# A change to a kernel

A Trainium2 kernel in raw Bass. Each change is traced through the code before it is run; then its result is given, and at the end why.

## The inputs

The reference program's inputs, by name, type and shape:

~~~text
x: float32 [16, 256, 256]
ctx_1024: float32 [16, 256, 256]
mask_BxSxS2_if1: int32 [16, 256, 256]
L0_attn_in_w: float32 [1024, 256]
L0_attn_conv_w: float32 [512, 1, 4]
L0_attn_conv_b: float32 [512]
L0_attn_xproj_w: float32 [48, 512]
L0_attn_dt_w: float32 [512, 16]
L0_attn_dt_b: float32 [512]
L0_attn_A_log: float32 [512, 16]
L0_attn_D: float32 [512]
L0_attn_out_w: float32 [256, 512]
L0_xattn_Wq: float32 [256, 256]
L0_xattn_bq: float32 [256]
L0_xattn_Wk: float32 [256, 256]
L0_xattn_bk: float32 [256]
L0_xattn_Wv: float32 [256, 256]
L0_xattn_bv: float32 [256]
L0_xattn_Wo: float32 [256, 256]
L0_xattn_bo: float32 [256]
L0_ffn_gate_w: float32 [7, 256]
L0_ffn_expert_bias: float32 [7]
L0_ffn_sw1: float32 [256, 256]
L0_ffn_sb1: float32 [256]
L0_ffn_sw2: float32 [256, 256]
L0_ffn_sb2: float32 [256]
L0_ffn_rw1: float32 [7, 256, 256]
L0_ffn_rb1: float32 [7, 256]
L0_ffn_rw2: float32 [7, 256, 256]
L0_ffn_rb2: float32 [7, 256]
L1_attn_wq: float32 [256, 1024]
L1_attn_wk_down: float32 [256, 64]
L1_attn_wv_down: float32 [256, 64]
L1_attn_wk_up: float32 [32, 128]
L1_attn_wv_up: float32 [32, 128]
L1_attn_wo: float32 [1024, 256]
L1_xattn_Wq: float32 [256, 256]
L1_xattn_bq: float32 [256]
L1_xattn_Wk: float32 [256, 256]
L1_xattn_bk: float32 [256]
L1_xattn_Wv: float32 [256, 256]
L1_xattn_bv: float32 [256]
L1_xattn_Wp: float32 [256, 256]
L1_xattn_bp: float32 [256]
L1_ffn_Wg: float32 [256, 8]
L1_ffn_W1: float32 [8, 256, 512]
L1_ffn_W2: float32 [8, 512, 256]
~~~

## The kernel

This version passes the check below. Parts that the changes do not touch are left out, as marked.

~~~python
from contextlib import ExitStack
import numpy as np
import concourse.bass as bass
from concourse import mybir
FP32 = mybir.dt.float32
BF16 = mybir.dt.bfloat16
F32R = mybir.dt.float32r
I32 = mybir.dt.int32
U32 = mybir.dt.uint32
ALU = mybir.AluOpType
ACT = mybir.ActivationFunctionType
AX = mybir.AxisListType
P = 128
BATCH, T, D = 16, 256, 256
TT = T // P
FT = D // P
DI = 512
DT = DI // P
NS = 16
RANK = 16
TAPS = 4
H, HD = 16, 16
GH, GKV, LAT, GHD = 8, 2, 32, 128
E0, E1, HID1 = 7, 8, 512
EPS = 1e-5
# ... lines 26 to 36 stand in the diff
    def __init__(self, eng, name, new_sem):
        self.eng, self.name, self.new_sem = eng, name, new_sem
        self.sems, self.count, self.seen = {}, {}, {}
        self.issued = 0
    def wait(self, after):
        for t in after:
            if t is None:
                continue
            sem, value, key = t
            if self.seen.get(key, 0) < value:
                self.eng.wait_ge(sem, value)
                self.seen[key] = value
    def step(self, stage, issue, after=()):
        self.wait(after)
        key = f"{self.name}_{stage}"
        if key not in self.sems:
            self.sems[key] = self.new_sem(key)
            self.count[key] = 0
        issue(self.eng).then_inc(self.sems[key], 1)
        self.count[key] += 1
        self.issued += 1
        return self.sems[key], self.count[key], key
    def all_steps(self):
        return [(self.sems[k], self.count[k], k) for k in self.sems]
class Dma:
    def __init__(self, engine, name, new_sem, turns):
        self.engine, self.name = engine, name
        self.sems = [new_sem(f"dma_{name}{i}") for i in range(turns)]
        self.count = [0] * turns
        self.at = 0
    def send(self, pairs, after=()):
        self.engine.wait(after)
        i = self.at % len(self.sems)
        self.at += 1
        for out, in_ in pairs:
            self.engine.eng.dma_start(out, in_).then_inc(self.sems[i], 16)
            self.count[i] += 16
        return self.sems[i], self.count[i], f"{self.name}{i}"
    def all_sent(self):
        return [(s, self.count[i], f"{self.name}{i}") for i, s in enumerate(self.sems) if self.count[i]]
# ... lines 77 to 87 left out
def by_clock(streams, ahead, pe):
    clock = 0.0
    start = [(-ahead[i], i) for i in range(len(streams))]
    while start:
        start.sort()
        at, i = start.pop(0)
# ... lines 94 to 96 left out
        clock += (pe.issued - issued) * PE_STEP
        if lag is not END:
            start.append((clock + (lag or YIELD_LAG) - ahead[i], i))
class Stream:
    def __init__(self, name):
        self.name = name
        self.normed = self.out = self.stored = None
class Bank:
    def __init__(self, tensor):
        self.t, self.free = tensor, None
def program(nc, a, out, scratch_q, scratch_o, scratch_v, scratch_x2, scratch_x2T, scratch_x, scratch_xT):
    ctx = ExitStack()
    phase = [ExitStack()]
    with ctx:
        def keep(name, shape, dt=FP32):
            return ctx.enter_context(nc.sbuf_tensor(name, shape, dt))
        def sb(name, shape, dt=FP32):
            return phase[0].enter_context(nc.sbuf_tensor(name, shape, dt))
        def new_sem(name):
            return ctx.enter_context(nc.semaphore(name))
        pe = Engine(nc.tensor, "pe", new_sem)
        dve = Engine(nc.vector, "dve", new_sem)
        act = Engine(nc.scalar, "act", new_sem)
        pool = Engine(nc.gpsimd, "pool", new_sem)
        sp = Engine(nc.sync, "sp", new_sem)
        ring = [Bank(ctx.enter_context(nc.psum_tensor(f"bank{i}", [P, 512], FP32))) for i in range(8)]
# ... lines 123 to 137 left out
        k_rows = lambda ap, k: ap.rearrange("(k p) n -> p k n", k=k)
        rows_of = lambda ap: ap.rearrange("(t p) d -> p t d", p=P)
        stats_of = lambda s: (sb("stats" + s, [P, TT, 6]), sb("mv" + s, [P, TT, 2]), sb("rstd" + s, [P, TT]))
        def routing_of(s):
# ... lines 142 to 144 left out
            return r + [pool.step("const", lambda e: e.memset(r[0][:, :, :], LOWEST))]
# ... lines 146 to 153 left out
        dma_w = {n: Dma(sp, "w_" + n, new_sem, 1) for n in ("const", "mamba", "x0", "route", "x1", "gqa", "fold")}
        ident_ready = dma_w["const"].send([(ident[:, :], a["ident"]), (iota[:, :], a["iota"])])
        const = pool.step("const", lambda e: e.memset(root[:, :], -0.5))
        in_w, l1 = weight("in_w", [P, FT, 2 * DI], k_rows(a["in_wT"], FT))
        conv_w, l2 = weight("conv_w", [P, DT, TAPS], k_rows(a["conv_w"], DT))
        conv_b, l3 = weight("conv_b", [P, DT], a["conv_b"])
        xproj, l4 = weight("xproj", [P, DT, 2 * NS + RANK], k_rows(a["xprojT"], DT))
        dt_w, l5 = weight("dt_w", [RANK, DI], a["dt_wT"])
        dt_b, l6 = weight("dt_b", [P, DT], a["dt_b"])
        A, l7 = weight("A_log", [P, DT, NS], k_rows(a["A_log"], DT))
        skip_w, l8 = weight("D", [P, DT], a["D"])
        out_w, l9 = weight("out_w", [P, DT, D], k_rows(a["out_wT"], DT))
        def attention_weights(layer):
            loads = []
            for m in "qkvo":
                xw[layer + m], l = weight(f"x{layer}{m}", [P, FT, D], k_rows(a[f"W{m}{layer}T"], FT))
# ... lines 170 to 177 left out
        xloads = attention_weights("0")
        head_block, l = weight("head_block", [H, D], a["head_block"])
        xloads.append(l)
        ones16 = sb("ones16", [P, H])
# ... lines 182 to 185 left out
        def layer_norm(s, bank, x_old, ready, y, yT, y_free):
# ... lines 187 to 197 left out
            k2 = pool.step(G, lambda e: e.tensor_tensor(rstd[:, :], rstd[:, :], root[:, :], ALU.pow), [k2, const])
# ... lines 199 to 201 left out
            yield NORM_LAG
            turned = ring.pop(0)
# ... lines 204 to 213 left out
        def mamba_stream(name):
# ... lines 215 to 218 left out
            s.x1 = x1 = sb("x1" + name, [P, TT, D])
            s.x1T = x1T = sb("x1T" + name, [P, FT, T])
            dma_x = Dma(sp, "x" + name, new_sem, 1)
            def load(b, after):
                return dma_x.send([(x_in[:, :, :], a["x"][b].rearrange("(t p) d -> p t d", p=P)),
                                   (xT_in[:, :, :], a["xT"][b].rearrange("(t p) d -> p t d", p=P))], after)
# ... lines 225 to 237 left out
            for t in (xx_pad, dA[0], dA[1]):
                edge = pool.step("const", lambda e: e.memset(t[:, :, 0:TAPS - 1], 0.0))
            def mamba(b, loaded, y_free):
                x, xT, G = x_in, xT_in, "mamba" + s.name
                for m in range(DT):
                    k = ring.pop(0)
                    for j in range(2):
                        for c in range(FT):
                            n0 = (2 * m + j) * P
                            t = pe.step(G, lambda e: e.matmul(k.t[:, j * T:(j + 1) * T], in_w[:, c, n0:n0 + P], xT[:, c, :],
                                                              start=c == 0, stop=c == FT - 1), [loaded, w_mamba, k.free])
# ... lines 249 to 271 left out
                k = ring.pop(0)
# ... lines 273 to 285 left out
                for m in range(2):
                    k = ring.pop(0)
# ... lines 288 to 304 left out
                t = act.step(G, lambda e: e.activation(delta[:, :, :], delta[:, :, :], ACT.Ln, bias=one[:, 0:1]), [t, const])
# ... lines 306 to 314 left out
                y_banks = [ring.pop(0), ring.pop(0)]
                decay, dbu, scanned, multiplied, summed_y, bank_of = {}, {}, {}, {}, {}, {}
                flat = lambda x: x[:, :, :].rearrange("p d t -> p (d t)")
                def spread(n):
                    k = bank_of[n] = ring.pop(0)
# ... lines 320 to 323 left out
                def inputs(n):
                    k = bank_of[n]
                    b_copied = act.step(G, lambda e: e.activation(b_all[n % 2][:, :], k.t[:, 0:T], ACT.Copy),
                                        [spread_done[n], dbu.get(n - 2)])
                    dbu[n] = pool.step(G, lambda e: e.tensor_tensor(
                        hs[n % 3][:, :, :], du[:, :, :], b_all[n % 2][:, :].unsqueeze(1).broadcast_to([P, DT, T]), ALU.mult),
                        [b_copied, du_ready, summed_y.get(n - 3, last_y[0])])
                    for d in range(DT):
                        decay[n] = act.step(G, lambda e: e.activation(dA[n % 2][:, d, 1:], delta[:, d, 1:], ACT.Exp,
                                                                      scale=A[:, d, n:n + 1]),
                                            [delta_ready, A_neg, edge, scanned.get(n - 2, last_scan[0])])
# ... lines 335 to 345 left out
                for n in range(NS):
# ... lines 347 to 361 left out
                    yield SCAN_LAG
                sum_state(NS - 1)
                yield
                scanning.pop()
# ... lines 366 to 375 left out
                k = ring.pop(0)
# ... lines 377 to 383 left out
                yield from layer_norm(s, k, x[:, :, :], [t2, loaded], x1, x1T, y_free())
                s.out = s.normed
            conv_read, last_scan, last_y = [], [None], [None]
            s.run, s.load = mamba, load
            return s
        def project(G, w, src, ready):
            k = ring.pop(0)
            for f in range(FT):
                for c in range(FT):
                    t = pe.step(G, lambda e: e.matmul(k.t[:, f * T:(f + 1) * T], w[:, c, f * P:(f + 1) * P], src[:, c, :],
                                                      start=c == 0, stop=c == FT - 1), ready + [k.free])
            return k, t
        def project_tokens(G, w, src, ready):
            k = ring.pop(0)
# ... lines 398 to 402 left out
        class Softmax:
            def __init__(self, name, split=True):
                self.split = split
                self.nmax = sb("nmax" + name, [P, TT, H])
                self.sums = sb("sums" + name, [P, TT, H])
                self.nlse = sb("nlse" + name, [P, TT, H])
                self.lseT = sb("lseT" + name, [H, T])
                self.probs = [sb(f"probs{name}{i}", [P, TT, T]) for i in range(3)]
                self.probs_read = {}
                if split:
                    self.lse3 = sb("lse3" + name, [96, T], BF16)
                    self.lse_mid = sb("lse_mid" + name, [H, T], BF16)
                    self.zeroed = pool.step("const", lambda e: e.memset(self.lse3[:, :], 0.0))
            def finish(self, G, heads, t, also=None):
# ... lines 417 to 420 left out
                yield LSE_LAG
                k = ring.pop(0)
# ... lines 423 to 437 left out
                yield SPLIT_LAG
                return t
        class Packer:
            def __init__(self, name, slot, raw="raw"):
                self.proj = sb("proj" + name, [P, FT, T])
                self.parts = sb("parts" + name, [P, 3, FT, T], BF16)
                self.raw = sb("raw" + name, [96, H, T], BF16) if raw else None
                self.store, self.load = Dma(sp, "store" + name, new_sem, 1), Dma(sp, "load" + name, new_sem, 1)
                self.slot, self.stored, self.raw_read = slot, None, None
            def pack(self, G, b, w, bias, scale, src, ready, order, dst=None, free=()):
                dst, free = (self.raw, [self.raw_read]) if dst is None else (dst, free)
                proj, parts = self.proj, self.parts
                k, t = project(G, w, src, ready)
                self.projected = t
                for f in range(FT):
                    t = dve.step(G, lambda e: e.tensor_scalar(proj[:, f, :], k.t[:, f * T:(f + 1) * T], bias[:, f:f + 1],
                                                              scale, ALU.add, ALU.mult), [t, self.stored] + ready)
                k.free = t
                ring.append(k)
                t = act.step(G, lambda e: e.activation(parts[:, 0, :, :], proj[:, :, :], ACT.Copy), [t, self.stored])
                t = pool.step(G, lambda e: e.tensor_tensor(proj[:, :, :], proj[:, :, :], parts[:, 0, :, :], ALU.subtract), [t])
                yield SPLIT_LAG
                t = act.step(G, lambda e: e.activation(parts[:, 1, :, :], proj[:, :, :], ACT.Copy), [t])
                t = pool.step(G, lambda e: e.tensor_tensor(parts[:, 2, :, :], proj[:, :, :], parts[:, 1, :, :], ALU.subtract), [t])
                self.stored = self.store.send(
                    [(scratch_q[b, self.slot, s].rearrange("(k p) t -> p k t", k=FT), parts[:, s, :, :]) for s in range(3)], [t])
                loaded = self.load.send(
                    [(dst[r * HD:(r + 1) * HD, :, :], scratch_q[b, self.slot, s].rearrange("(c e) t -> e c t", e=HD))
                     for r, s in enumerate(order)], [self.stored] + list(free))
                yield PACK_LAG
                return loaded
            def reorder(self, G, packed, ready):
                for tile in range(2):
                    self.raw_read = dve.step(G, lambda e: e.tensor_copy(
                        packed[:, :, tile * P:(tile + 1) * P].rearrange("p h (c t) -> p h c t", t=T // H // 2),
                        self.raw[:, :, :].rearrange("p c (h i t) -> p h i c t", h=H, i=2)[:, :, tile]), ready)
                return self.raw_read
        def keys_stream_0():
# ... lines 476 to 481 left out
            V = sb("V0", [P, TT, D])
# ... lines 483 to 486 left out
            k_packed = [sb(f"k_packed0{i}", [96, H, T], BF16) for i in range(2)]
            Vpad = [sb(f"Vpad{i}", [P, TT, H, 2 * HD]) for i in range(2)]
            v_cols = [sb(f"v_cols{i}", [H, D]) for i in range(2)]
            dma_ctx = Dma(sp, "ctx0", new_sem, 1)
            zeroed = [pool.step("const", lambda e: e.memset(v[:, :, :, :], 0.0)) for v in Vpad][1]
            loaded_read = []
            def load(b):
                return dma_ctx.send([(ctxT[:, :, :], rows_of(a["ctxT"][b])), (mask[:, :, :], rows_of(a["mask"][b])),
                                     (maskT[:, :, :], rows_of(a["maskT"][b]))], loaded_read)
            def run(b, ctx_ready, free):
                G, i = "k0", b % 2
                yield from ()
# ... lines 499 to 502 left out
                k = ring.pop(0)
                for c in range(TT):
                    t = pe.step(G, lambda e: e.matmul(k.t[:, 0:T], onesb[:, :], keepT[i][:, c, :], start=c == 0, stop=c == TT - 1),
                                [keep_ready, const, k.free])
                t = dve.step(G, lambda e: e.tensor_scalar(any_kept, k.t[:, 0:T], 0.0, NEG, ALU.is_gt, ALU.mult), [t, packer.stored])
# ... lines 508 to 513 left out
                k, t = project_tokens(G, xw["0v"], ctxT, [ctx_ready, w_xattn])
                v_read = t
                v_ready = dve.step(G, lambda e: e.tensor_tensor(
                    V[:, :, :], halves(k), xw["0bv"][:, :].unsqueeze(1).broadcast_to([P, TT, D]), ALU.add),
                    [t, w_xattn, neg_read[0]])
                k.free = v_ready
                ring.append(k)
                for c in range(TT):
                    for odd in range(2):
                        at = slice(odd * HD, (odd + 1) * HD)
                        pad_ready = pool.step(G, lambda e: e.tensor_copy(
                            Vpad[i][:, c, :, :].rearrange("p (g o) n -> p g o n", o=2)[:, :, odd, at],
                            V[:, c, :].rearrange("p (g o n) -> p g o n", o=2, n=HD)[:, :, odd, :]),
                            [v_ready, zeroed] + free)
                yield 2
                k = ring.pop(0)
                for c in range(TT):
                    t = pe.step(G, lambda e: e.matmul(k.t[0:H, 0:D], ones16[:, :], V[:, c, :], start=c == 0, stop=c == TT - 1),
                                [v_ready, k.free, const])
                cols_ready = dve.step(G, lambda e: e.tensor_tensor(v_cols[i][:, :], k.t[0:H, 0:D], head_block[:, :], ALU.mult),
# ... lines 534 to 536 left out
                k = ring.pop(0)
# ... lines 538 to 546 left out
                packed = yield from packer.pack(G, b, xw["0k"], xw["0bk"], 1.0, ctxT, [ctx_ready, w_xattn], PARTS_K,
# ... lines 548 to 555 left out
            s.load, s.run = load, run
            return s
        def cross_stream_0(keys):
# ... lines 559 to 563 left out
            q_packed = sb("q_packed0", [96, H, T], BF16)
            attT = packer.proj
            s.x2, s.x2T = sb("x2", [P, TT, D]), sb("x2T", [P, FT, T])
            def run(b, x_ready, xT_ready, x, xT, y, yT, y_free):
                G = "x0"
                yield from ()
                biased = pool.step(G, lambda e: e.tensor_tensor(
                    y[:, :, :], x[:, :, :], xw["0bo"][:, :].unsqueeze(1).broadcast_to([P, TT, D]), ALU.add),
                    [x_ready, w_xattn] + y_free)
                packing = packer.pack(G, b, xw["0q"], xw["0bq"], HD ** -0.5, xT, [xT_ready, w_xattn], PARTS_Q, q_packed,
# ... lines 574 to 577 left out
                q_ready = yield from packing
                while b not in keys.ready:
                    yield 5
                (hide, keepT, v_neg, k_packed, Vpad, v_cols,
                 hide_ready, v_neg_ready, k_ready, pad_ready, cols_ready) = keys.ready[b]
                for h in range(H):
                    k = ring.pop(0)
# ... lines 585 to 598 left out
                lse_ready = yield from soft.finish(G, H, t2, t)
                acc = ring.pop(0)
                scored = {}
                def score(h):
                    k = ring.pop(0)
# ... lines 604 to 607 left out
                    scored[h] = dve.step(G, lambda e: e.tensor_tensor(probs[h % 3][:, :, :], halves(k), keepT[:, :, :], ALU.mult),
                                         [t, probs_read.get(h % 3)])
# ... lines 610 to 614 left out
                for f in range(FT):
                    pe.step(G, lambda e: e.matmul(acc.t[:, f * T:(f + 1) * T], v_cols[:, f * P:(f + 1) * P], soft.lseT[:, :],
                                                  start=True, stop=False), [lse_ready, cols_ready, acc.free])
                    for h in range(8 * f, 8 * f + 8):
                        if h + 2 < H:
                            score(h + 2)
                        row = (h % 8) // 2 * 2 * HD
                        for c in range(TT):
                            t = pe.step(G, lambda e: e.matmul(acc.t[row:row + 2 * HD, f * T:(f + 1) * T], Vpad[:, c, h, :],
# ... lines 624 to 632 left out
                k, t = project_tokens(G, xw["0o"], attT, [t, w_xattn])
                yield from layer_norm(s, k, y[:, :, :], [t, biased], y, yT, y_free)
# ... lines 635 to 640 left out
        def route(buffers, G, n, xT, gate_w, bias, ready):
            logits, top, top_i, top_f, wts, comb, comb2, padded = buffers
            k = ring.pop(0)
            for tt in range(TT):
                for c in range(FT):
                    t = route_read[0] = pe.step(G, lambda e: e.matmul(
                        k.t[:, tt * 8:tt * 8 + n], xT[:, c, tt * P:(tt + 1) * P], gate_w[:, c, :],
# ... lines 648 to 672 left out
        def ffn0_stream():
# ... lines 674 to 679 left out
            def run(b, ready, x, xT, y, yT, y_free):
                G = "f0"
                E = E0 + 1
                comb = s.routing[5]
                routed = route(s.routing, G, E0, xT, gate0, gbias, [ready, w_route])
                routed = dve.step(G, lambda e: e.memset(comb[:, :, E0:E], 1.0), [routed])
                yield ROUTE_LAG
                k = ring.pop(0)
                for tt in range(TT):
                    t = pe.step(G, lambda e: e.transpose(k.t[0:E, tt * P:(tt + 1) * P], comb[:, tt, :], ident[:, :]),
                                [routed, k.free])
                turned = dve.step(G, lambda e: e.tensor_copy(combT[:, :], k.t[0:E, 0:T]), [t])
# ... lines 692 to 694 left out
                def up(j):
                    k = ring.pop(0)
                    for f in range(FT):
                        for c in range(FT):
                            t = pe.step(G, lambda e: e.matmul(k.t[:, f * T:(f + 1) * T], w1_0[:, j, c, f * P:(f + 1) * P],
                                                              xT[:, c, :], start=c == 0, stop=c == FT - 1),
                                        [ready, w_ffn0[j], k.free])
# ... lines 702 to 707 left out
                for j in range(E):
                    up(j)
                k = ring.pop(0)
# ... lines 711 to 717 left out
                for j in range(E):
                    k = ring.pop(0)
                    for tt in range(TT):
                        for f in range(FT):
                            t2 = pe.step(G, lambda e: e.matmul(k.t[:, tt * D:(tt + 1) * D], hid[j][:, f, tt * P:(tt + 1) * P],
                                                               w2_0[:, j, f, :], start=f == 0, stop=f == FT - 1),
                                         [hidden[j], k.free])
                    if j < E - 1:
# ... lines 726 to 732 left out
                yield from layer_norm(s, k, x_sum[:, :, :], [t2, t], y, yT, y_free)
                x_sum_read[0] = s.normed[0]
                hid_read[0] = t2
                s.read = [s.normed[0], t2, turned]
            s.run = run
            return s
        def gqa_stream():
            s = Stream("G")
            s.stats = stats_of("G")
            soft = Softmax("G")
            nmax, sums, lse3, probs, probs_read = soft.nmax, soft.sums, soft.lse3, soft.probs, soft.probs_read
            proj = sb("projG", [P, FT, T])
            attT = sb("attTG", [P, FT, T])
            K4 = sb("K4", [P, GKV, T])
# ... lines 747 to 753 stand in the diff
                k = ring.pop(0)
                for g in range(GKV):
                    for c in range(FT):
                        t = pe.step(G, lambda e: e.matmul(k.t[:, g * T:(g + 1) * T],
                                                          kdown4[:, c, g, :, :].rearrange("p r l -> p (r l)"), xT[:, c, :],
                                                          start=c == 0, stop=c == FT - 1), [xT_ready, kdown4_done, k.free])
                k_ready = act.step(G, lambda e: e.activation(K4[:, :, :], halves(k), ACT.Copy), [t])
                k.free = k_ready
                ring.append(k)
                k = ring.pop(0)
                W = GKV * LAT
                for tt in range(TT):
                    for c in range(FT):
                        t = pe.step(G, lambda e: e.matmul(k.t[:, tt * W:(tt + 1) * W], xT[:, c, tt * P:(tt + 1) * P], vdown[:, c, :],
# ... lines 768 to 773 left out
                for h in range(GH):
                    r, g = 32 * (h % 4), h // 4
                    k = ring.pop(0)
                    for q, at, n in ((0, 0, P), (1, P, T)):
                        pe.step(G, lambda e: e.matmul(k.t[:, at:at + n], proj[r:r + LAT, g, q * P:(q + 1) * P], K4[r:r + LAT, g, 0:n],
# ... lines 779 to 789 left out
                lse_ready = yield from soft.finish(G, GH, t3)
                acc = ring.pop(0)
                ready = {}
                def score(h):
                    r, g = 32 * (h % 4), h // 4
                    k = ring.pop(0)
                    for c, at, q0 in ((0, 0, 0), (1, T, P)):
                        n = T - q0
                        pe.step(G, lambda e: e.matmul(k.t[:, at:at + n], K4[r:r + LAT, g, c * P:(c + 1) * P], proj[r:r + LAT, g, q0:T],
# ... lines 799 to 802 left out
                    ready[h] = act.step(G, lambda e: e.activation(flat[:, 0:T + P], k.t[:, 0:T + P], ACT.Exp), [t, probs_read.get(h % 3)])
# ... lines 804 to 808 left out
                for h in range(GH):
                    r, g = 32 * (h % 4), h // 4
                    if h + 2 < GH:
                        score(h + 2)
                    flat = probs[h % 3][:, :, :].rearrange("p c t -> p (c t)")
                    pe.step(G, lambda e: e.matmul(acc.t[r:r + LAT, g * T:(g + 1) * T], VL[:, 0, g * LAT:(g + 1) * LAT], flat[:, 0:T],
                                                  start=True, stop=False), [ready[h], v_ready, acc.free])
                    t = pe.step(G, lambda e: e.matmul(acc.t[r:r + LAT, g * T + P:(g + 1) * T], VL[:, 1, g * LAT:(g + 1) * LAT],
# ... lines 817 to 822 left out
                k, t = project_tokens(G, Wvo, attT, [t])
                yield from layer_norm(s, k, x[:, :, :], [t, x_ready], y, yT, y_free)
# ... lines 825 to 827 left out
        def keys_stream():
# ... lines 829 to 831 left out
            V = sb("V", [P, TT, D])
            s.k_packed = [sb(f"k_packed{i}", [96, H, T], BF16) for i in range(2)]
            s.Vb = [sb(f"Vb{i}", [P, 2 * H, HD]) for i in range(2)]
            dma_ctx = Dma(sp, "ctxK", new_sem, 2)
            dma_v_store, dma_v_load = Dma(sp, "v_store", new_sem, 1), Dma(sp, "v_load", new_sem, 2)
            s.stores = [packer.store, dma_v_store]
            ctx_read, ctx_loaded, v_stored = {}, {}, [None]
            HT = T // H // 2
            def load(b):
                ctx_loaded[b] = dma_ctx.send([(ctxT[b % 2][:, :, :], rows_of(a["ctxT"][b]))], ctx_read.get(b - 2, []))
            def run(b, free):
                G = "kv"
                Vb = s.Vb[b % 2]
                ready = [w_xattn, ctx_loaded[b]]
                k, t = project_tokens(G, xw["1v"], ctxT[b % 2], ready)
                read = [t]
                t = dve.step(G, lambda e: e.tensor_tensor(V[:, :, :], halves(k), xw["1bv"][:, :].unsqueeze(1).broadcast_to([P, TT, D]),
                                                          ALU.add), [t, w_xattn, v_stored[0]])
                k.free = t
                ring.append(k)
                stored = v_stored[0] = dma_v_store.send([(scratch_v[b].rearrange("(t p) d -> p t d", p=P), V[:, :, :])], [t])
                v_ready = dma_v_load.send(
                    [(Vb[c * HT:(c + 1) * HT, :, :],
                      scratch_v[b].rearrange("(j t) (c e) -> c t j e", t=HT, e=HD)[c]) for c in range(H)], [stored] + free)
# ... lines 856 to 862 stand in the diff
            s.ready = {}
            s.load, s.run = load, run
            return s
        def cross_stream(keys):
            s = Stream("X")
            s.stats = stats_of("X")
            soft = Softmax("X")
# ... lines 870 to 876 stand in the diff
            s.stores = [packer.store, dma_o_store]
            BT = T // H
            HT = BT // 2
            def run(b, x_ready, xT_ready, x, xT, y, yT, y_free):
                G = "x1"
                x_read = []
                loaded = yield from packer.pack(G, b, xw["1q"], xw["1bq"], HD ** -0.5, xT, [xT_ready, w_xattn], PARTS_Q)
                x_read.append(packer.stored)
                ordered = packer.reorder(G, q_packed, [loaded, softmaxed[0]])
                while b not in keys.ready:
                    yield 5
                k_ready, v_ready = keys.ready[b]
                k_packed, Vb = keys.k_packed[b % 2], keys.Vb[b % 2]
                yield REORDER_LAG
                for h in range(H):
                    k = ring.pop(0)
# ... lines 893 to 904 left out
                lse_ready = yield from soft.finish(G, H, t3)
                ready = {}
                def score(h):
                    k = ring.pop(0)
# ... lines 909 to 916 left out
                    ready[h] = act.step(G, lambda e: e.activation(flat[:, 0:T + P], k.t[:, 0:T + P], ACT.Exp), [t, probs_read.get(h % 3)])
# ... lines 918 to 922 left out
                for h in range(H):
                    if h + 2 < H:
                        score(h + 2)
                    if h % 2 == 0:
                        acc = ring.pop(0)
                    at = (h % 2) * T
                    flat = probs[h % 3][:, :, :].rearrange("p c t -> p (c t)")
                    pe.step(G, lambda e: e.matmul(acc.t[0:HD, at:at + T], Vb[:, 2 * h, :], flat[:, 0:T], start=True, stop=False),
                            [ready[h], v_ready, acc.free])
                    t = pe.step(G, lambda e: e.matmul(acc.t[0:HD, at + P:at + T], Vb[:, 2 * h + 1, :], flat[:, T:T + P],
                                                      start=False, stop=True))
# ... lines 934 to 946 stand in the diff
                    [x_ready, w_xattn, x_sum_read[0]])
                yield O_LAG
                k, t = project_tokens(G, xw["1o"], attT, [t, w_xattn])
                att_read[0] = t
                s.read = [biased] + x_read
                yield from layer_norm(s, k, x_sum[:, :, :], [t, biased], y, yT, y_free)
                x_sum_read[0] = s.normed[0]
            softmaxed, x_sum_read, o_stored, att_read = [None], [None], [None], [None]
            s.keys_read = {}
            s.run = run
# ... lines 957 to 960 left out
        x_loaded = {0: mambas[0].load(0, [])}
        w_mamba = dma_w["mamba"].send([l1, l2, l3, l4, l5, l6, l7, l8, l9])
        consts_raw = mambas[1].hs[0][:, :, :].rearrange("p d t -> p (d t)")[:, 0:5 * P + 32]
        consts_loaded = dma_w["fold"].send([(consts_raw, a["consts"])])
        x_loaded[1] = mambas[1].load(1, [])
        ctx_loaded = {0: keys0.load(0)}
        w_xattn = dma_w["x0"].send(xloads)
        consts_ready = dve.step("const", lambda e: e.tensor_copy(consts[:, :], consts_raw), [consts_loaded])
        for t, value in ((one, 1.0), (ones16, 1.0), (onesb, 1.0)):
            const = pool.step("const", lambda e: e.memset(t[:, :], value))
        A_exp = act.step("const", lambda e: e.activation(A[:, :, :], A[:, :, :], ACT.Exp), [w_mamba])
        A_neg = pool.step("const", lambda e: e.tensor_scalar(A[:, :, :], A[:, :, :], -1.0, None, ALU.mult), [A_exp])
# ... lines 973 to 993 stand in the diff
                yield from first.run(b, *m_out[b], m.x1, m.x1T, first.x2, first.x2T, [x2_out[0]])
                x2_stored[b] = x2_out[0] = dma_x2.send(
                    [(rows_of(scratch_x2[b]), first.x2[:, :, :]), (rows_of(scratch_x2T[b]), first.x2T[:, :, :])],
                    list(first.normed))
                yield
        m_out = {}
        by_clock([mamba_of(0), mamba_of(1), keys_0(), attention_0()], AHEAD_1, pe)
        phase_1_done = next_phase([dma_x2] + first.stores + keys0.stores)
        E = E0 + 1
        w1_0 = sb("w1_0", [P, E, FT, D])
        w2_0 = sb("w2_0", [P, E, FT, D])
        b1_0, f3 = weight("b1_0", [P, E, FT], a["b1_0"])
        b2_0, f4 = weight("b2_0", [E, D], a["b2_0"])
        gate0, f5 = weight("gate0", [P, FT, E0], k_rows(a["gate0T"], FT))
        gbias, f6 = weight("gbias", [P, E0], a["gbias"].partition_broadcast(P))
        xloads = attention_weights("1")
        kdown, g1 = weight("kdown", [P, FT, GKV * LAT], k_rows(a["wk_down"], FT))
        vdown, g2 = weight("vdown", [P, FT, GKV * LAT], k_rows(a["wv_down"], FT))
        kup, g3 = weight("kup", [P, LAT], a["wk_upT"])
        vup, g4 = weight("vup", [P, LAT], a["wv_upT"])
        kdown4 = sb("kdown4", [P, FT, GKV, 4, LAT])
        Wqk = sb("Wqk", [P, FT, GH * LAT])
        Wvo = sb("Wvo", [P, FT, D])
        pool.wait(phase_1_done)
        sp.wait(phase_1_done)
        for e in (pe, dve, act):
            e.wait(phase_1_done)
        x2 = [(sb(f"x2_{i}", [P, TT, D]), sb(f"x2T_{i}", [P, FT, T])) for i in range(2)]
        x3 = [(sb(f"x3_{i}", [P, TT, D]), sb(f"x3T_{i}", [P, FT, T])) for i in range(2)]
        x4 = [(sb(f"x4_{i}", [P, TT, D]), sb(f"x4T_{i}", [P, FT, T])) for i in range(2)]
        x5 = [(sb(f"y5_{i}", [P, TT, D]), sb(f"y5T_{i}", [P, FT, T])) for i in range(2)]
        ffn, gqa, keys = ffn0_stream(), gqa_stream(), keys_stream()
# ... lines 1026 to 1087 stand in the diff
                x4_read[b] = cross.read
                y, yT = x5[b % 2]
# ... lines 1090 to 1098 stand in the diff
            e.wait(phase_2_done)
        G = "f1"
        FH = HID1 // P
        x5 = [sb(f"x5_{i}", [P, TT, D]) for i in range(2)]
        x5T = [sb(f"x5T_{i}", [P, FT, T]) for i in range(2)]
        y6 = [sb(f"y6_{i}", [P, TT, D]) for i in range(2)]
        hid1 = [Split(sb, f"hid1_{i}", [P, FH, T]) for i in range(2)]
        gate1, gate1_load = weight("gate1", [P, FT, E1], k_rows(a["Wg"], FT), alloc=sb)
        w1_1 = Split(sb, "w1_1", [P, E1, FT, HID1])
        w2_1 = Split(sb, "w2_1", [P, E1, FH, D])
        w1_raw = sb("w1_raw", [P, 2, FT, HID1])
# ... lines 1110 to 1114 left out
        dma_out = Dma(sp, "out", new_sem, 2)
        dma_x5 = Dma(sp, "x5", new_sem, 2)
        def load_x5(b, after):
            return dma_x5.send([(x5[b % 2][:, :, :], scratch_x[b].rearrange("(t p) d -> p t d", p=P)),
                                (x5T[b % 2][:, :, :], scratch_xT[b].rearrange("(k p) t -> p k t", p=P))], after)
        x5_loaded = [load_x5(0, [])]
        gate_loaded = Dma(sp, "gate1", new_sem, 1).send([gate1_load])
        dma_expert = [Dma(sp, f"expert{j}", new_sem, 1) for j in range(2)]
        w_loaded, split_of = {}, {}
        def load_expert(j):
            w_loaded[j] = dma_expert[j % 2].send([(w1_raw[:, j % 2, :, :], k_rows(a["W1"][j], FT)), (w2_raw[:, j % 2, :, :], k_rows(a["W2"][j], FH))],
            [split_of.get(j - 2)])
# ... lines 1127 to 1130 left out
        def w_split(j):
            if j not in split_of:
                w1_1.divide(act, pool, G, (slice(None), j), w1_raw[:, j % 2, :, :], [w_loaded[j]])
                split_of[j] = w2_1.divide(dve, pool, G, (slice(None), j), w2_raw[:, j % 2, :, :], [w_loaded[j]])
                if j + 2 < E1:
# ... lines 1136 to 1138 left out
        def prepare(b):
            loaded = x5_loaded[b]
            ready = xT_split[b % 2].divide(dve, pool, G, (slice(None),) * 3, x5T[b % 2][:, :, :], [loaded, up_read.get(b - 2)])
            routed = route(s.routing[b % 2], G, E1, x5T[b % 2], gate1, None, [loaded, gate_loaded])
            prepared[b] = routed, ready, [ready, route_read[0]]
        def up(b, j):
            xT, ready = xT_split[b % 2], prepared[b][1]
            for m in range(FH // 2):
                k = ring.pop(0)
                for i in range(2):
                    f = 2 * m + i
                    for c in range(FT):
                        t = split_matmul(G, k.t[:, i * T:(i + 1) * T], w1_1, (slice(None), j, c, slice(f * P, (f + 1) * P)),
                                         xT, (slice(None), c, slice(None)), c == 0, c == FT - 1,
                                         [ready, w_split(j), k.free])
                h, at = hid1[j % 2], slice(2 * m, 2 * m + 2)
                upper = act.step(G, lambda e: e.activation(h.hi[:, at, :], halves(k), ACT.Relu),
                                 [t, hid_free.get(j % 2)])
                hidden[j] = dve.step(G, lambda e: e.scalar_tensor_tensor(
                    h.lo[:, at, :], halves(k), 0.0, h.hi[:, at, :].bitcast(FP32), ALU.max, ALU.subtract), [upper])
                k.free = hidden[j]
# ... lines 1160 to 1175 stand in the diff
                    for f in range(FH):
                        t2 = split_matmul(G, k.t[:, tt * D:(tt + 1) * D], hid1[j % 2], (slice(None), f, slice(tt * P, (tt + 1) * P)),
                                          w2_1, (slice(None), j, f, slice(None)), f == 0, f == FH - 1,
                                          [hidden[j], k.free])
                hid_free[j % 2] = t2
                src = x if j == 0 else x_sum
                for tt in range(TT):
                    t = dve.step(G, lambda e: e.scalar_tensor_tensor(
                        x_sum[:, tt, :], k.t[:, tt * D:(tt + 1) * D], comb[:, tt, j:j + 1], src[:, tt, :],
# ... lines 1185 to 1191 stand in the diff
            for tt in range(TT):
                t = dve.step(G, lambda e: e.bn_stats(st[:, tt, :], x_sum[:, tt, :]), [t])
            for tt in range(TT):
                t = dve.step(G, lambda e: e.bn_aggr(mv[:, tt, :], st[:, tt, :]), [t])
            t2 = dve.step(G, lambda e: e.tensor_scalar(rstd[:, :], mv[:, :, 1], EPS, None, ALU.add), [t])
            t2 = pool.step(G, lambda e: e.tensor_tensor(rstd[:, :], rstd[:, :], root[:, :], ALU.pow), [t2])
            for tt in range(TT):
                t = dve.step(G, lambda e: e.tensor_scalar(y[:, tt, :], x_sum[:, tt, :], mv[:, tt, 0:1], rstd[:, tt:tt + 1],
                                                          ALU.subtract, ALU.mult), [t2, t, y_sent.get(b % 2)])
            y_sent[b % 2] = dma_out.send([(out[b].rearrange("(t p) d -> p t d", p=P), y[:, :, :])], [t])
        sp.wait(dma_out.all_sent())
# ... lines 1203 to 1205 left out
def constants():
# ... lines 1207 to 1211 left out
    head_block = np.zeros((H, D), np.float32)
    for h in range(H):
        head_block[h, h * HD:(h + 1) * HD] = 1
# ... lines 1215 to 1220 left out
def kernel(**inputs):
    import numpy as _np
    import concourse.bacc as _bacc
    from concourse import mybir as _mybir
    from concourse.bass_utils import run_bass_kernel_spmd as _run
# ... lines 1226 to 1228 left out
    host = {
        "x": i["x"], "xT": i["x"].transpose(0, 2, 1), "ctxT": i["ctx_1024"].transpose(0, 2, 1),
# ... lines 1231 to 1234 left out
        "w1_0": _np.concatenate([i[e + "rw1"], i[e + "sw1"][None]]), "b1_0": _np.concatenate([i[e + "rb1"], i[e + "sb1"][None]]),
        "w2_0": _np.concatenate([i[e + "rw2"], i[e + "sw2"][None]]), "b2_0": _np.concatenate([i[e + "rb2"], i[e + "sb2"][None]]),
        "gate0T": i[e + "gate_w"].T, "gbias": i[e + "expert_bias"],
        "wqT": i[r + "wq"].T, "wk_down": i[r + "wk_down"], "wv_down": i[r + "wv_down"],
        "wk_upT": i[r + "wk_up"].T, "wv_upT": i[r + "wv_up"].T, "wo": i[r + "wo"],
# ... lines 1240 to 1257 left out
    out = nc.dram_tensor("out_0", (BATCH, T, D), FP32, kind="ExternalOutput").ap()
    scratch_q = nc.dram_tensor("scratch_q", (BATCH, 4, 3, D, T), BF16, kind="Internal").ap()
    scratch_o = nc.dram_tensor("scratch_o", (BATCH, D, T), FP32, kind="Internal").ap()
    scratch_v = nc.dram_tensor("scratch_v", (BATCH, T, D), FP32, kind="Internal").ap()
    scratch_x = nc.dram_tensor("scratch_x", (BATCH, T, D), FP32, kind="Internal").ap()
    scratch_xT = nc.dram_tensor("scratch_xT", (BATCH, D, T), FP32, kind="Internal").ap()
    scratch_x2 = nc.dram_tensor("scratch_x2", (BATCH, T, D), FP32, kind="Internal").ap()
    scratch_x2T = nc.dram_tensor("scratch_x2T", (BATCH, D, T), FP32, kind="Internal").ap()
    program(nc, aps, out, scratch_q, scratch_o, scratch_v, scratch_x2, scratch_x2T, scratch_x, scratch_xT)
    got = _run(nc, [arrays], core_ids=[0])
    return got.results[0]["out_0"]
~~~

## The check

Each version is built for the chip and then run in the instruction-level simulator with its race detector on. The run must end, and the outputs must be finite and agree with the reference within bounds. A version can fail by a data race, a semaphore race, a deadlock, NaN or inf, wrong values, a read of memory that it has not written, or a refusal by the build. The simulator fills memory that was never written with NaN and refuses most reads of bytes that still belong to an earlier tile.

## Change 1, to the kernel above

~~~diff
--- before.py
+++ after.py
@@ -26,11 +26,20 @@
 NEG = -1e9
 HIDE = -1e30
 LOWEST = -3e38
-AHEAD_1 = (0, 0, 0, 12)
+AHEAD_1 = (0,0,0,10)
 AHEAD_2 = (0, 0, 0, 4)
-PE_STEP = 0.25
+PE_STEP = 0.2
 YIELD_LAG = 0.5
-LSE_LAG, SPLIT_LAG, PACK_LAG, REORDER_LAG, O_LAG, ROUTE_LAG, NORM_LAG, SCAN_LAG = 4, 3, 12, 3, 8, 9, 5, 2
+LSE_LAG = 4
+SPLIT_LAG = 3
+PACK_LAG = 12
+REORDER_LAG = 3
+O_LAG = 8
+ROUTE_LAG = 9
+NORM_LAG = 5
+SCAN_LAG = 2
+FOLD_LAG = 25
+KEYS_LAG = 14
 PARTS_Q = (0, 0, 1, 1, 0, 2)
 PARTS_K = (0, 1, 0, 1, 2, 0)
 class Engine:
@@ -747,7 +756,7 @@
             VL = sb("VL", [P, TT, GKV * LAT])
             def run(b, x_ready, xT_ready, x, xT, y, yT, y_free):
                 G = "g1"
-                k, t = project(G, Wqk, xT, [xT_ready, fold_done])
+                k, t = project(G, Wqk, xT, [xT_ready, fold_done[0]])
                 q_ready = act.step(G, lambda e: e.activation(proj[:, :, :], halves(k), ACT.Copy, scale=GHD ** -0.5), [t])
                 k.free = q_ready
                 ring.append(k)
@@ -856,7 +865,7 @@
                 yield 5
                 loaded = yield from packer.pack(G, b, xw["1k"], xw["1bk"], 1.0, ctxT[b % 2], ready, PARTS_K)
                 ctx_read[b] = read + [packer.stored]
-                if b + 2 < BATCH:
+                if b + 2 < 16:
                     load(b + 2)
                 s.ready[b] = [packer.reorder(G, s.k_packed[b % 2], [loaded] + free), v_ready]
                 yield
@@ -870,7 +879,8 @@
             nmax, sums, lse3, probs, probs_read = soft.nmax, soft.sums, soft.lse3, soft.probs, soft.probs_read
             packer = Packer("X", 3)
             q_packed = sb("q_packedX", [96, H, T], BF16)
-            blkT = sb("blkT", [HD, H, T])
+            s.blk = sb("blkT", [P, H, T])
+            blkT = s.blk[0:HD, :, :]
             attT = sb("attTX", [P, FT, T])
             x_sum = sb("x_sumX", [P, TT, D])
             dma_o_store, dma_o_load = Dma(sp, "o_store", new_sem, 1), Dma(sp, "o_load", new_sem, 1)
@@ -934,13 +944,13 @@
                     probs_read[h % 3] = t
                     if h % 2:
                         t = act.step(G, lambda e: e.activation(
-                            blkT[:, :, (h - 1) * BT:(h + 1) * BT].rearrange("p c (i t) -> p c i t", t=HT),
+                            s.blk[0:HD, :, (h - 1) * BT:(h + 1) * BT].rearrange("p c (i t) -> p c i t", t=HT),
                             acc.t[0:HD, :].rearrange("p (i c t) -> p c i t", c=H, t=HT), ACT.Copy), [t, o_stored[0]])
                         acc.free = t
                         ring.append(acc)
                     yield
                 s.keys_read[b] = [probs_read[(H - 1) % 3]]
-                stored = o_stored[0] = dma_o_store.send([(scratch_o[b].rearrange("(c e) t -> e c t", e=HD), blkT[:, :, :])], [t])
+                stored = o_stored[0] = dma_o_store.send([(scratch_o[b].rearrange("(c e) t -> e c t", e=HD), blkT)], [t])
                 t = dma_o_load.send([(attT[:, :, :], scratch_o[b].rearrange("(k p) t -> p k t", k=FT))], [stored, att_read[0]])
                 biased = pool.step(G, lambda e: e.tensor_tensor(
                     x_sum[:, :, :], x[:, :, :], xw["1bo"][:, :].unsqueeze(1).broadcast_to([P, TT, D]), ALU.add),
@@ -973,21 +983,21 @@
         dma_x2 = Dma(sp, "x2_store", new_sem, 2)
         x2_stored, x2_out = {}, [None]
         def mamba_of(i):
-            for b in range(i, BATCH, 2):
+            for b in range(i, 16, 2):
                 yield from mambas[i].run(b, x_loaded[b], lambda: first.x1_read.get(b - 2) if b >= 2 else [])
                 m_out[b] = mambas[i].out
-                if b + 2 < BATCH:
+                if b + 2 < 16:
                     x_loaded[b + 2] = mambas[i].load(b + 2, list(mambas[i].out))
                 yield
         def keys_0():
-            for b in range(BATCH):
+            for b in range(16):
                 while b - 2 not in first.keys_read and b >= 2:
                     yield 5
                 yield from keys0.run(b, ctx_loaded[b], first.keys_read.get(b - 2, []))
-                if b + 1 < BATCH:
+                if b + 1 < 16:
                     ctx_loaded[b + 1] = keys0.load(b + 1)
         def attention_0():
-            for b in range(BATCH):
+            for b in range(16):
                 while b not in m_out:
                     yield 5
                 m = mambas[b % 2]
@@ -1026,62 +1036,67 @@
         cross = cross_stream(keys)
         dma_x2_load, dma_x5_store = Dma(sp, "x2_load", new_sem, 2), Dma(sp, "x5_store", new_sem, 2)
         w_route = dma_w["route"].send([f3, f4, f5, f6])
-        w_gqa = dma_w["gqa"].send([g1, g2, g3, g4])
-        w_ffn0 = [Dma(sp, f"expert0_{j}", new_sem, 1).send(
-            [(w1_0[:, j, :, :], k_rows(a["w1_0"][j], FT)), (w2_0[:, j, :, :], k_rows(a["w2_0"][j], FT))]) for j in range(E)]
-        w_xattn = dma_w["x1"].send(xloads)
-        for g in range(GKV):
-            for r in range(4):
-                kdown4_done = pool.step("const", lambda e: e.tensor_copy(
-                    kdown4[:, :, g, r, :], kdown[:, :, g * LAT:(g + 1) * LAT]), [w_gqa])
-        folded, fold_dma = [w_gqa], [Dma(sp, f"fold{i}", new_sem, 1) for i in range(2)]
-        fold_read = {}
-        fold_in = [x5[i][0][:, :, :].rearrange("p t d -> p (t d)") for i in range(2)]
-        for h in range(GH):
-            wq_wo = fold_in[h % 2]
-            loaded = fold_dma[h % 2].send([(wq_wo[:, 0:D], a["wqT"][h * GHD:(h + 1) * GHD, :]),
-                                           (wq_wo[:, D:2 * D], a["wo"][h * GHD:(h + 1) * GHD, :])], [fold_read.get(h % 2)])
-            k = ring.pop(0)
-            for c in range(FT):
-                t = pe.step("fold", lambda e: e.matmul(k.t[:, c * LAT:(c + 1) * LAT], wq_wo[:, c * P:(c + 1) * P],
-                                                       kup[:, :], start=True, stop=True), [loaded, k.free, w_gqa])
-            r = 32 * (h % 4)
-            t = pe.step("fold", lambda e: e.matmul(k.t[r:r + LAT, D:2 * D], vup[:, :], wq_wo[:, D:2 * D],
-                                                   start=True, stop=True))
-            fold_read[h % 2] = t
-            dve.step("fold", lambda e: e.tensor_copy(
-                Wqk[:, :, h * LAT:(h + 1) * LAT], k.t[:, 0:FT * LAT].rearrange("p (c l) -> p c l", c=FT)), [t])
-            k.free = fold_done = dve.step("fold", lambda e: e.tensor_copy(Wvo[r:r + LAT, h // 4, :], k.t[r:r + LAT, D:2 * D]))
-            ring.append(k)
         x2_loaded, x3_ready, x4_ready, stored_5 = {}, {}, {}, {}
         x2_read, x3_read, x4_read = {}, {}, {}
         def load_x2(b):
             x, xT = x2[b % 2]
             x2_loaded[b] = dma_x2_load.send([(x[:, :, :], rows_of(scratch_x2[b])), (xT[:, :, :], rows_of(scratch_x2T[b]))],
                                             [x2_stored[b]] + x2_read.get(b - 2, []))
+        load_x2(0)
+        keys.load(0)
+        w_gqa = dma_w["gqa"].send([g1, g2, g3, g4])
+        w_ffn0 = [Dma(sp, f"expert0_{j}", new_sem, 1).send(
+            [(w1_0[:, j, :, :], k_rows(a["w1_0"][j], FT)), (w2_0[:, j, :, :], k_rows(a["w2_0"][j], FT))]) for j in range(E)]
+        w_xattn = dma_w["x1"].send(xloads)
+        fold_in = cross.blk[:, :, :].rearrange("p h t -> p (h t)").rearrange("p (h n) -> p h n", h=GH)
+        fold_loaded = dma_w["fold"].send([(fold_in[:, :, 0:D], a["wqT"].rearrange("(h p) n -> p h n", p=GHD)),
+                                          (fold_in[:, :, D:2 * D], a["wo"].rearrange("(h p) n -> p h n", p=GHD))])
+        fold_done = [None]
+        for g in range(GKV):
+            for r in range(4):
+                kdown4_done = pool.step("const", lambda e: e.tensor_copy(
+                    kdown4[:, :, g, r, :], kdown[:, :, g * LAT:(g + 1) * LAT]), [w_gqa])
+        def fold():
+            yield FOLD_LAG
+            for h in range(GH):
+                wq_wo = fold_in[:, h, :]
+                k = ring.pop(0)
+                for c in range(FT):
+                    t = pe.step("fold", lambda e: e.matmul(k.t[:, c * LAT:(c + 1) * LAT], wq_wo[:, c * P:(c + 1) * P],
+                                                           kup[:, :], start=True, stop=True), [fold_loaded, k.free, w_gqa])
+                r = 32 * (h % 4)
+                t = pe.step("fold", lambda e: e.matmul(k.t[r:r + LAT, D:2 * D], vup[:, :], wq_wo[:, D:2 * D],
+                                                       start=True, stop=True))
+                dve.step("fold", lambda e: e.tensor_copy(
+                    Wqk[:, :, h * LAT:(h + 1) * LAT], k.t[:, 0:FT * LAT].rearrange("p (c l) -> p c l", c=FT)), [t])
+                k.free = fold_done[0] = dve.step("fold", lambda e: e.tensor_copy(Wvo[r:r + LAT, h // 4, :], k.t[r:r + LAT, D:2 * D]))
+                ring.append(k)
+                yield 2
         def ffn_of_all():
-            for b in range(BATCH):
+            for b in range(16):
                 while b - 2 not in x3_read and b >= 2:
                     yield 5
                 yield from ffn.run(b, x2_loaded[b], *x2[b % 2], *x3[b % 2], x3_read.get(b - 2, []))
                 x3_ready[b], x2_read[b] = ffn.normed, ffn.read
-                if b + 2 < BATCH:
+                if b + 2 < 16:
                     load_x2(b + 2)
                 yield
         def gqa_of_all():
-            for b in range(BATCH):
+            yield from fold()
+            for b in range(16):
                 while b not in x3_ready or (b - 2 not in x4_read and b >= 2):
                     yield 5
                 yield from gqa.run(b, *x3_ready[b], *x3[b % 2], *x4[b % 2], x4_read.get(b - 2, []))
                 x4_ready[b], x3_read[b] = gqa.normed, gqa.read
                 yield
         def keys_of_all():
-            for b in range(BATCH):
+            yield KEYS_LAG
+            for b in range(16):
                 while b - 2 not in cross.keys_read and b >= 2:
                     yield 5
                 yield from keys.run(b, cross.keys_read.get(b - 2, []))
         def cross_of_all():
-            for b in range(BATCH):
+            for b in range(16):
                 while b not in x4_ready:
                     yield 5
                 yield from cross.run(b, *x4_ready[b], *x4[b % 2], *x5[b % 2], [stored_5.get(b - 2)])
@@ -1090,9 +1105,8 @@
                 stored_5[b] = dma_x5_store.send([(rows_of(scratch_x[b]), y[:, :, :]), (rows_of(scratch_xT[b]), yT[:, :, :])],
                                                 list(cross.normed))
                 yield
-        for b in range(2):
-            load_x2(b)
-            keys.load(b)
+        load_x2(1)
+        keys.load(1)
         by_clock([ffn_of_all(), gqa_of_all(), keys_of_all(), cross_of_all()], AHEAD_2, pe)
         phase_2_done = next_phase(keys.stores + cross.stores + [dma_x5_store])
         for e in (pe, dve, act, pool, sp):
@@ -1160,16 +1174,16 @@
                 ring.append(k)
         prepare(0)
         up(0, 0)
-        for b in range(BATCH):
+        for b in range(16):
             x, xT, y, loaded, comb = x5[b % 2], xT_split[b % 2], y6[b % 2], x5_loaded[b], s.routing[b % 2][5]
             routed, ready, x5T_read = prepared[b]
             t = None
             for j in range(E1):
-                if j == E1 // 2 and b + 1 < BATCH:
+                if j == E1 // 2 and b + 1 < 16:
                     prepare(b + 1)
                 if j + 1 < E1:
                     up(b, j + 1)
-                elif b + 1 < BATCH:
+                elif b + 1 < 16:
                     up(b + 1, 0)
                 k = ring.pop(0)
                 for tt in range(TT):
@@ -1185,7 +1199,7 @@
                         ALU.mult, ALU.add), [t2, t, routed, loaded])
                 k.free = t
                 ring.append(k)
-            if b + 2 < BATCH:
+            if b + 2 < 16:
                 x5_loaded.append(load_x5(b + 2, [t] + x5T_read))
             up_read[b] = t2
             st, mv, rstd = s.stats
~~~

### Trace

1. The diff, hunk by hunk.
 - Constants: `AHEAD_1` last entry 12 to 10, `PE_STEP` 0.25 to 0.2, lags split one per line, new `FOLD_LAG = 25` and `KEYS_LAG = 14`. Emission order only.
 - `gqa` run: `fold_done` becomes `fold_done[0]`.
 - `BATCH` becomes the literal 16 in many loops, with `BATCH = 16` still defined.
 - Cross stream: `blkT` goes from `[HD, H, T]` to `s.blk` of `[P, H, T]`, with `blkT` as its first 16 partitions; the act write and the store follow.
 - Phase 2 setup: `load_x2(0)` and `keys.load(0)` move before the weights. The fold's eight two-part loads into `x5` become one send of two DMAs into `cross.blk` on `dma_w["fold"]`. The fold compute becomes a generator run by `gqa_of_all`; `keys_of_all` yields 14 first; `load_x2(1)` and `keys.load(1)` stay at the end.

2. Space. `[16, 16, 256]` fp32 takes 16*256*4 = 16384 bytes per partition, and an SBUF tensor of fewer partitions still reserves its bytes on all 128. `[128, 16, 256]` takes the same 16384. Nothing grows, and two semaphores (`fold0`, `fold1`) vanish.

3. Shapes of the fold input. `cross.blk` flattens to `[128, 4096]`, and `"p (h n) -> p h n", h=GH` with GH = 8 gives n = 512 = 2*D. `fold_in[:, :, 0:D]` is `[128, 8, 256]`. `a["wqT"]` has GH*GHD = 1024 rows of 256, so `"(h p) n -> p h n", p=GHD` gives `[128, 8, 256]`; `wo` likewise. Head h, partition p is row h*128 + p, which is what the old slice `h * GHD:(h + 1) * GHD` gave. For h = 0, 4, 7 the rows are 0, 512, 896 onwards. The partition dimension is dim 0 and the later steps stay inside a 4096-element row, as the Trainium skill's SBUF page requires of an engine operand and its DMA page of a DMA's SBUF side. `wq_wo = fold_in[:, h, :]` is `[128, 512]`, and the matmul operands keep their old shapes.

4. Could the second use of `dma_w["fold"]` confuse a wait? The first send was `consts_loaded`: value 16, key `w_fold0`. The new send adds 2*16 and returns 48. PE waits for 48, the whole count. Could dve's wait for 16 be met by the new increments? `consts_ready` is a dve step of phase 1, and the new DMAs are issued after `sp.wait(phase_1_done)`. The body of `next_phase` is left out, but dve's phase-1 steps come after that wait in its own queue, and the phase-2 reuse of memory rests on the same handover. The DMA page's caution, that two in-flight DMAs sharing a semaphore make partial counts ambiguous, does not bite, because only the full 48 is waited for.

5. Who writes `blk` bytes before the fold reads them, and who overwrites them later? The DMAs fill all 128 partitions and all 4096 columns; PE waits `[fold_loaded, k.free, w_gqa]` at the first matmul of each h. The third matmul of an iteration, with `vup`, has no wait but follows on PE; `w_gqa` covers `g4`. The later writer is act in cross: `s.blk[0:HD, :, (h - 1) * BT:(h + 1) * BT]` after `[t, o_stored[0]]`, with `o_stored[0]` None on the first trip. Is that act write ordered after the fold's PE reads? Cross b = 0 is not emitted until `x4_ready[0]`, set after `gqa.run`, whose first `project` waits `fold_done[0]`. That token is dve's last fold copy (count 16 of `dve_fold`), which follows a dve step waiting on PE's h = 7 matmul. The `t` of cross is a PE step later on the same queue, and the Trainium skill's TensorE page has matmuls starting and completing in program order. The chain closes on act's wait for `t`.

6. `fold_done = [None]`: could gqa read None? `gqa_of_all` opens with `yield from fold()`, so all eight trips are emitted before `gqa.run`. After h = 7 the entry holds dve count 16. The read is at call time. `Wvo` is read with `[t]` only, but PE has already waited for count 16, past both the `Wqk` and `Wvo` copies. `kdown4_done` is still assigned outside, before the streams run.

7. PSUM in the fold. Each trip pops one bank, issues two `[128, 32]` products and one `[32, 256]` product into disjoint columns, each `start=True, stop=True`, and appends the bank again before `yield 2`. No bank is held across a yield, and nothing accumulates, so cleared written bits do no harm. `k.free` is dve's last copy, after the first in dve's queue. The next user waits on it.

8. The moved loads. `x2_loaded`, `x2_read` and `load_x2` are defined before the call. `load_x2(0)` waits on `x2_stored[0]` and an empty list, on sp, after `sp.wait(phase_1_done)`. Turns: trip 0 on semaphore 0, trip 1 on semaphore 1, as before. `keys.load(0)` and `keys.load(1)` take the two turns in the same order. `load` needs no `w_xattn`; `run` does, and by then it holds the layer-1 token.

9. Removed waits. The old loads waited on `fold_read` because two buffers were recycled; one buffer for each of 8 heads needs none. The old fold wrote `x5`, which cross also writes as y; that hazard disappears.

10. Can the new lags hang the build? gqa sits until about clock 25 while ffn is emitting b = 0; ffn waits for `x3_read` by polling with `yield 5`. Lines 94 to 96 of `by_clock` are left out; whether the clock follows `at` is not visible. Polls of 5 beside `PACK_LAG = 12` already exist, so a clock that stood still would not be a new trait. Every wait token is of an already emitted step, so no reordering makes a cycle of waits.

11. Can a changed order lose a dependency? Guards are by dictionary: `b - 2 not in x3_read`, `b not in keys.ready`, `b not in x4_ready`. For b = 0, 1 nothing is needed; for b = 8 the reader of b = 6 must be present; at b = 15 no `load(b + 2)` occurs. The one without a printed guard is `first.x1_read.get(b - 2)` in mamba, evaluated after 16 scan yields of 2, which is at least 32 clock units. Where `x1_read` is set is left out. Starting attention at 10 rather than 12 ahead shifts this little. Ring occupancy in phase 1 likewise depends on left-out lines; an empty pop is possible in principle but nothing printed shows it.

12. Weighing. The riskiest new access is the act write into `s.blk` over bytes the fold read, closed by its wait on `t` behind gqa's `[xT_ready, fold_done[0]]`. No fault is found in the printed lines; what remains is the schedule shift through hidden guards. The forecast is that the version will pass.

Verdict before the run: it passes the check (chance of passing: 87 in 100).

### Result

The version passed the check.

## Why change 1 passed

A near version produced NaN or inf:

~~~text
output 0 (16, 256, 256): relative error nan (under 2e-2 is asked for); farthest at (6, 0, 0): nan for 0.4679557979106903; 655360 of 1048576 elements are not finite
~~~

From that version to this one (the hunks that bear on the fault; one other is left out):

~~~diff
--- before.py
+++ after.py
@@ -866,5 +866,5 @@
                 loaded = yield from packer.pack(G, b, xw["1k"], xw["1bk"], 1.0, ctxT[b % 2], ready, PARTS_K)
                 ctx_read[b] = read + [packer.stored]
-                if b + 2 < 6:
+                if b + 2 < 16:
                     load(b + 2)
                 s.ready[b] = [packer.reorder(G, s.k_packed[b % 2], [loaded] + free), v_ready]
@@ -984,19 +984,19 @@
         x2_stored, x2_out = {}, [None]
         def mamba_of(i):
-            for b in range(i, 6, 2):
+            for b in range(i, 16, 2):
                 yield from mambas[i].run(b, x_loaded[b], lambda: first.x1_read.get(b - 2) if b >= 2 else [])
                 m_out[b] = mambas[i].out
-                if b + 2 < 6:
+                if b + 2 < 16:
                     x_loaded[b + 2] = mambas[i].load(b + 2, list(mambas[i].out))
                 yield
         def keys_0():
-            for b in range(6):
+            for b in range(16):
                 while b - 2 not in first.keys_read and b >= 2:
                     yield 5
                 yield from keys0.run(b, ctx_loaded[b], first.keys_read.get(b - 2, []))
-                if b + 1 < 6:
+                if b + 1 < 16:
                     ctx_loaded[b + 1] = keys0.load(b + 1)
         def attention_0():
-            for b in range(6):
+            for b in range(16):
                 while b not in m_out:
                     yield 5
@@ -1074,15 +1074,15 @@
                 yield 2
         def ffn_of_all():
-            for b in range(6):
+            for b in range(16):
                 while b - 2 not in x3_read and b >= 2:
                     yield 5
                 yield from ffn.run(b, x2_loaded[b], *x2[b % 2], *x3[b % 2], x3_read.get(b - 2, []))
                 x3_ready[b], x2_read[b] = ffn.normed, ffn.read
-                if b + 2 < 6:
+                if b + 2 < 16:
                     load_x2(b + 2)
                 yield
         def gqa_of_all():
             yield from fold()
-            for b in range(6):
+            for b in range(16):
                 while b not in x3_ready or (b - 2 not in x4_read and b >= 2):
                     yield 5
@@ -1092,10 +1092,10 @@
         def keys_of_all():
             yield KEYS_LAG
-            for b in range(6):
+            for b in range(16):
                 while b - 2 not in cross.keys_read and b >= 2:
                     yield 5
                 yield from keys.run(b, cross.keys_read.get(b - 2, []))
         def cross_of_all():
-            for b in range(6):
+            for b in range(16):
                 while b not in x4_ready:
                     yield 5
@@ -1175,14 +1175,14 @@
         prepare(0)
         up(0, 0)
-        for b in range(6):
+        for b in range(16):
             x, xT, y, loaded, comb = x5[b % 2], xT_split[b % 2], y6[b % 2], x5_loaded[b], s.routing[b % 2][5]
             routed, ready, x5T_read = prepared[b]
             t = None
             for j in range(E1):
-                if j == E1 // 2 and b + 1 < 6:
+                if j == E1 // 2 and b + 1 < 16:
                     prepare(b + 1)
                 if j + 1 < E1:
                     up(b, j + 1)
-                elif b + 1 < 6:
+                elif b + 1 < 16:
                     up(b + 1, 0)
                 k = ring.pop(0)
@@ -1200,5 +1200,5 @@
                 k.free = t
                 ring.append(k)
-            if b + 2 < 6:
+            if b + 2 < 16:
                 x5_loaded.append(load_x5(b + 2, [t] + x5T_read))
             up_read[b] = t2
~~~

Nothing breaks because every literal bound equals the tensor's batch. `out` is declared `(BATCH, T, D)` with `BATCH, T, D = 16, 256, 256`. Its only printed writer is `dma_out.send([(out[b].rearrange(...), y[:, :, :])], [t])`, inside the last phase's loop. That loop now reads `for b in range(16)`, so `out[0]` to `out[15]` are all stored.

The near version has `for b in range(6)` there and in the earlier streams, and 6 in the `b + 1` and `b + 2` guards. It is consistent with itself and ends, but `out[6]` to `out[15]` are never stored. That is 10 * 256 * 256 = 655360 elements, exactly the non-finite count, and the farthest element is `(6, 0, 0)`, the first one unwritten. The rule that decides it is the check's own: memory never written holds NaN.

The other exposed place is the fold, moved into `cross.blk`. PE waits for `fold_loaded`, and `yield from fold()` emits all eight heads before `gqa.run`. There `project(G, Wqk, xT, [xT_ready, fold_done[0]])` holds PE behind the last fold copy. Act's later write into `s.blk` waits on a PE step issued after that. The printed hunks of the near version's diff do not touch the fold. How either version behaves on a chip is not run.

The trace in hindsight. The forecast was right. Steps 5 and 6 decided it, ordering the reuse of `s.blk` and the read of `fold_done[0]`. One clause is loose: step 4, "dve's phase-1 steps come after that wait in its own queue". It holds of dve's wait for 16, since `consts_ready` is issued ahead of the phase-1 streams; it would be false of `e.wait(phase_1_done)`, which follows them. The conclusion there stands. The counts recompute: 16 + 2*16 = 48, 8*2 = 16 dve fold copies, 8*512 = 4096 columns.

The trace noted the literal 16 in step 1 and the end at b = 15 in step 11, but never checked that the last loop stores all of `out`, which is where the near version fails. Steps 10 and 11 rested on left-out scheduler lines and on where `x1_read` is set; the pass settles both for these lag values only.

To carry over. When a change replaces a named batch size by a literal in many loops, compare each literal with the output's first dimension, above all in the loop that holds the output store, and count the elements left unwritten.
